# A change to a kernel

A Trainium2 kernel in raw Bass. Each change is traced through the code before it is run; then its result is given, and at the end why.

## The inputs

The reference program's inputs, by name, type and shape:

~~~text
x: float32 [4, 512, 512]
ctx_2048: float32 [4, 512, 512]
g_xattn: float32 [1]
g_ffn: float32 [1]
L0_ffn_gamma: float32 [512]
L0_ffn_beta: float32 [512]
L0_ffn_mu: float32 [512, 16, 128]
L0_ffn_scale: float32 [1]
L0_ffn_W1: float32 [16, 512, 128]
L0_ffn_b1: float32 [16, 128]
L0_ffn_W2: float32 [16, 128, 512]
L0_ffn_b2: float32 [16, 512]
~~~

## The kernel

This version passes the check below. Parts that the changes do not touch are left out, as marked.

~~~python
from contextlib import ExitStack
import concourse.bass as bass
from concourse import mybir
ALU = mybir.AluOpType
ACT = mybir.ActivationFunctionType
AX_X = mybir.AxisListType.X
F32 = mybir.dt.float32
F32R = mybir.dt.float32r
F16 = mybir.dt.float16
BF16 = mybir.dt.bfloat16
I32 = mybir.dt.int32
P = 128
FP8_MAX = 448.0
ACT_EPS, W_EPS = 1e-4, 1e-6
LN_EPS, L2_EPS = 1e-5, 1e-12
EXP_MASK = 0x7F800000
UNIT = 2.0 ** 13
LOGIT_ROOM = 60.0
def flamingo_block(nc, x, ctx_w, g_xattn, g_ffn, gamma, beta, mu, scale, w1, b1, w2, b2, out):
    B, N, D = x.shape
    _, E, S = mu.shape
    H = w1.shape[2]
    KD = D // P
    NT = N // P
    G = 4
    NG = E // G
    W = G * S
# ... lines 28 to 31 left out
    mu_dram = mu.rearrange("(k p) e s -> p k (e s)", p=P)
# ... lines 33 to 35 left out
    with ExitStack() as es:
        def sb(name, shape, dt=F32):
            return es.enter_context(nc.sbuf_tensor(name, shape, dt))
        def sem(name):
            return es.enter_context(nc.semaphore(name))
        acc = [es.enter_context(nc.psum_tensor(f"acc{t}", [P, D], F32)) for t in range(NT)]
        ps_l = es.enter_context(nc.psum_tensor("ps_l", [P, N], F32))
        ps_zh = es.enter_context(nc.psum_tensor("ps_zh", [P, N], F32))
        ps_t = es.enter_context(nc.psum_tensor("ps_t", [P, N], F32))
        ps_y = es.enter_context(nc.psum_tensor("ps_y", [P, N], F32))
        ident = sb("ident", [P, P])
        ident16 = sb("ident16", [P, P], BF16)
        gx = sb("gx", [P, 1])
        gf = sb("gf", [P, 1])
        sc_in = sb("sc_in", [P, 1])
# ... lines 51 to 56 left out
        gam = sb("gam", [P, D])
        bet = sb("bet", [P, D])
# ... lines 59 to 63 left out
        mu_norm = sb("mu_norm", [P, 2, E])
        w1_hi = sb("w1_hi", [P, KD, E * H], F16)
        w1_lo = sb("w1_lo", [P, KD, E * H], F16)
        w1_max = sb("w1_max", [P, KD])
        w1_unit = sb("w1_unit", [P, 5])
# ... lines 69 to 87 left out
        eT = sb("eT", [P, G, N])
        den = sb("den", [P, G])
        rden = sb("rden", [P, G])
        hn = sb("hn", [P, G, H])
        mass = sb("mass", [P, 2 * NT, E])
        mass_sum = sb("mass_sum", [P, NT, E])
        z_row = sb("z_row", [P, NT])
        z_inv = sb("z_inv", [P, NT])
        with nc.sbuf_tensor("prod", [P, 2, D], F32) as prod:
            pass
        massT_hi = sb("massT_hi", [E, N], F32R)
        massT_lo = sb("massT_lo", [E, N], F32R)
        b2_raw, diag, ones = prod[0:E, 0, :], prod[:, 1, 0:2 * P].rearrange("p (a c) -> p a c", c=P), hn[:, 0, :]
        with nc.sbuf_tensor("mu_raw", [P, KD, E * S], F32) as mu_raw, nc.sbuf_tensor("w1_raw", [P, KD, E * H], F32) as w1_raw:
            pass
        e_hi = sb("e_hi", [P, G, NT, S], F32R)
        e_lo = sb("e_lo", [P, G, NT, S], F32R)
        y_hi = sb("y_hi", [P, NT, W], F32R)
        y_lo = sb("y_lo", [P, NT, W], F32R)
        eT_hi = sb("eT_hi", [P, G, N], F32R)
        eT_lo = sb("eT_lo", [P, G, N], F32R)
        h_hi = sb("h_hi", [P, G, H], F32R)
        h_lo = sb("h_lo", [P, G, H], F32R)
        z_hi = sb("z_hi", [P, N], F32R)
        z_lo = sb("z_lo", [P, N], F32R)
        last = sb("last", [P, NT, D])
        x1_dram = nc.dram_tensor("x1_dram", [B * N, D], F32, kind="Internal").ap()
        consts_in, b2_in, b1_in = sem("consts_in"), sem("b2_in"), sem("b1_in")
        mu_in = [sem(f"mu_in{i}") for i in range(KD)]
        w1_in = [sem(f"w1_in{i}") for i in range(KD)]
# ... lines 118 to 124 left out
        tanh_done, dve_small, dve_w1 = sem("tanh_done"), sem("dve_small"), sem("dve_w1")
        mu_squared, mu_summed, mu_clamped, mu_rooted = sem("mu_squared"), sem("mu_summed"), sem("mu_clamped"), sem("mu_rooted")
        mu_diag, mu_spread, mu_scaled, mu_hi_done, mu_lo_done = sem("mu_diag"), sem("mu_spread"), sem("mu_scaled"), sem("mu_hi_done"), sem("mu_lo_done")
        w1_all_max, w1_hi_done, w1_lo_done = sem("w1_all_max"), sem("w1_hi_done"), sem("w1_lo_done")
# ... lines 129 to 131 left out
        q_done, q_turned, q_copied = sem("q_done"), sem("q_turned"), sem("q_copied")
        prod_done, prod_scaled, prod_added = sem("prod_done"), sem("prod_scaled"), sem("prod_added")
        var1_done, rstd1_done, var2_done, rstd2_done = sem("var1_done"), sem("rstd1_done"), sem("var2_done"), sem("rstd2_done")
        ln_done, affine_done, squares_done, l2_done = sem("ln_done"), sem("affine_done"), sem("squares_done"), sem("l2_done")
        rl2_done, unit_done, unit_turned, uT_hi_done, uT_lo_done = (sem("rl2_done"), sem("unit_done"), sem("unit_turned"),
                                                                    sem("uT_hi_done"), sem("uT_lo_done"))
        dve_early, dve_link, pool_early, pool_link = sem("dve_early"), sem("dve_link"), sem("pool_early"), sem("pool_link")
# ... lines 139 to 151 left out
        EARLY_BANKS = (ps_y, ps_l, ps_zh, ps_t)
        FIRST_Q = 3 * NT
        class Chain:
            def __init__(self, engine, semaphore, start=0):
                self.engine, self.semaphore, self.start, self.count = engine, semaphore, start, 0
            def then(self, instruction):
                self.count += 1
                instruction.then_inc(self.semaphore, 1)
                self.engine.wait_ge(self.semaphore, self.start + self.count)
# ... lines 161 to 166 left out
        def flat(ap):
            return ap.rearrange("p a b -> p (a b)")
        def nth(b, t):
            return b * NT + t
        def nth_product(b, t, kb):
            return b * (NT * KD) + ((t // 2) * 2 * KD + 2 * kb + t % 2)
# ... lines 173 to 179 left out
        def _(sp):
            def load_ctx(b, t, n, later):
                if later:
                    sp.wait_ge(q_done, n - 1)
                sp.dma_start(work[:, t % 2, 0, :], ctx_rows[bass.ds((b % B) * N + t * P, P), :]).then_inc(ctx_in[t % 2], 16)
            def load_x(b, t):
                sp.dma_start(x1[:, t, :], x_rows[bass.ds((b % B) * N + t * P, P), :]).then_inc(x_in[t], 16)
            def store_x1(b, t):
                sp.wait_ge(prod_added, nth_product(b, t, KD - 1) + 1)
                sp.dma_start(x1_dram[bass.ds(b * N + t * P, P), :], x1[:, t, :]).then_inc(x1_stored[t], 16)
            def load_b1(n, g):
                if n is not None:
                    sp.wait_ge(hb_done, n)
                sp.dma_start(b1_bc[:, :], b1_flat[bass.ds(g * W, W)].partition_broadcast(P)).then_inc(b1_in, 16)
            def outputs(b):
                for t in range(NT):
                    sp.wait_ge(out_written[t], (b + 1) * 16)
                    hold(sp)
                    sp.wait_ge(x1_stored[t], b * 16 + 16)
                    sp.dma_start(last[:, t, :], x1_dram[bass.ds(b * N + t * P, P), :]).then_inc(last_in[t], 16)
                for t in range(NT):
                    sp.wait_ge(out_ready, nth(b, t) + 1)
                    sp.dma_start(out_rows[bass.ds(b * N + t * P, P), :], last[:, t, :]).then_inc(out_written[t], 16)
            for t in range(NT):
# ... lines 204 to 219 stand in the diff
            sp.wait_ge(unit_turned, NT)
            for t in range(NT):
                load_ctx(1, t, 2 * NT + t, True)
                sp.wait_ge(x1_stored[t], 16)
                load_x(1, t)
            with sp.Fori(0, B - 1) as b:
                load_b1(b * NG + 1, 1)
                load_b1(b * NG + 2, 2)
# ... lines 228 to 232 left out
                sp.wait_ge(unit_turned, nth(b + 1, NT - 1) + 1)
                n = b * (2 * NT) + (FIRST_Q + NT)
                load_ctx(b + 2, 0, n, True)
                load_ctx(b + 2, 1, n + 1, True)
                for t in range(NT):
                    sp.wait_ge(x1_stored[t], b * 16 + 32)
# ... lines 239 to 246 left out
            for t in range(NT):
                sp.wait_ge(out_written[t], 16 * B + 16)
        @block.gpsimd
        def _(pool):
# ... lines 251 to 255 left out
            def root(b, t, col_in, waits, col_out, exponent, done):
                w = t % 2
                pool.wait_ge(waits, nth(b, t) + 1)
                src = stat[:, w, 7:8] if col_in is None else norm[:, w, col_in:col_in + 1]
                nc.gpsimd.tensor_tensor(norm[:, w, col_out:col_out + 1], src, exponent, ALU.pow).then_inc(done, 1)
            def x_rstd(b, t):
                root(b, t, None, x_var_done, 0, mhalf[:, 0:1], x_rstd_done)
            def rstd1(b, t):
                root(b, t, None, var1_done, 1, mhalf[:, 0:1], rstd1_done)
            def rstd2(b, t):
                root(b, t, None, var2_done, 2, mhalf[:, 0:1], rstd2_done)
            def l2(b, t):
                root(b, t, 3, squares_done, 4, half[:, :], l2_done)
            def round_(n, w, link, first=False):
# ... lines 270 to 274 left out
                nc.gpsimd.tensor_tensor(q16[:, w, :], a, m, ALU.subtract).then_inc(q_done, 1)
            def add(b, t, kb):
                pool.wait_ge(prod_scaled, nth_product(b, t, kb) + 1)
                nc.gpsimd.tensor_tensor(x1[:, t, :], x1[:, t, :], prod[:, t % 2, :], ALU.add).then_inc(prod_added, 1)
            def affine(b, t, link):
                y = work[:, t % 2, 0, :]
                pool.wait_ge(ln_done, nth(b, t) + 1)
                link.then(nc.gpsimd.tensor_tensor(y, y, gam[:, :], ALU.mult))
                nc.gpsimd.tensor_tensor(y, y, bet[:, :], ALU.add).then_inc(affine_done, 1)
# ... lines 284 to 286 left out
            def split_w2(b, e):
# ... lines 288 to 291 left out
                nc.gpsimd.tensor_scalar(w2_hi[:, s, :], w2_raw[:, :], 1.0, 1.0, ALU.mult, ALU.mult).then_inc(w2_half, 1)
                pool.wait_ge(w2_half, i + 1)
                nc.gpsimd.tensor_tensor(w2_lo[:, s, :], w2_raw[:, :], w2_hi[:, s, :].bitcast(F32), ALU.subtract).then_inc(w2_split, 1)
                pool.wait_ge(w2_split, i + 1)
                load_w2(b, (e + 1) % E)
            c = Chain(pool, pool_const)
            c.then(nc.gpsimd.memset(mhalf[:, :], -0.5))
            c.then(nc.gpsimd.memset(half[:, :], 0.5))
            c.then(nc.gpsimd.memset(ident[:, :], 0.0))
            c.then(nc.gpsimd.affine_select(out=ident[:, :], in_=ident[:, :], compare_op=ALU.not_equal, fill=1.0,
                                           base=0, pattern=[[-1, P]], channel_multiplier=1))
            c.then(nc.gpsimd.tensor_copy(ident16[:, :], ident[:, :]))
            nc.gpsimd.memset(ones, 1.0).then_inc(ones_done, 1)
            load_w2(0, 0)
            link = Chain(pool, pool_early)
            for t in range(0, NT, 2):
                for i in (t, t + 1):
                    reduce_weights(0, i)
                for i in (t, t + 1):
                    round_(i, i % 2, link, first=(i < 2))
            for t in range(0, NT, 2):
                for i in (t, t + 1):
                    x_rstd(0, i)
                for i in (t, t + 1):
# ... lines 316 to 333 stand in the diff
                for i in (t, t + 1):
                    round_(2 * NT + i, i % 2, link)
            def batch(b, aside):
                link = Chain(pool, pool_link, b * POOL_LINKS)
                n_x, n_w = b * (2 * NT) + FIRST_Q, b * (2 * NT) + (FIRST_Q + NT)
                if not aside:
                    for e in range(E):
                        split_w2(b, e)
# ... lines 342 to 352 left out
                add(b + 1, 0, 0)
# ... lines 354 to 411 left out
        def _(act):
            def scale_blocks(n, w):
                act.wait_ge(q_scale_done, n + 1)
                a = work[:, w, 0, :]
                for kb in range(KD):
                    cols = slice(kb * P, (kb + 1) * P)
                    ins = nc.scalar.activation(a[:, cols], a[:, cols], ACT.Copy, scale=quant[:, w, kb:kb + 1])
                ins.then_inc(q_scaled, 1)
            def keep_w(n, t, bank):
                act.wait_ge(q_turned, n + 1)
                nc.scalar.activation(wT[:, :, t * P:(t + 1) * P], by_block(banks16(bank)), ACT.Copy).then_inc(q_copied, 1)
            def keep_x(n, t, bank):
                act.wait_ge(q_turned, n + 1)
                nc.scalar.activation(qT[:, t, :, :], by_block(banks16(bank)), ACT.Copy).then_inc(q_copied, 1)
            def squares(b, t):
# ... lines 427 to 429 left out
            def unit(b, t):
# ... lines 431 to 433 left out
            def keep_u(b, t, par, bank):
                act.wait_ge(unit_turned, nth(b, t) + 1)
                hold(act)
                nc.scalar.activation(u_view(uT_hi, par, t), by_block(bank[:, :]), ACT.Copy).then_inc(uT_hi_done, 1)
# ... lines 438 to 444 left out
            def split_y(i, j, par):
                act.wait_ge(y_done, i + j + 1)
                hold(act)
                nc.scalar.activation(y_hi[:, j, :], ps_y[:, :], ACT.Copy, scale=y_scale[:, bass.ds(par * NT + j, 1)]).then_inc(y_hi_done, 1)
            def split_e(i, j):
                act.wait_ge(t_done, i + j + 1)
                nc.scalar.activation(e_hi[:, j, :, :], ps_t[:, :].rearrange("p (t s) -> p t s", s=S), ACT.Copy).then_inc(e_hi_done, 1)
            def split_z(i, j):
                act.wait_ge(z_done, i + j + 1)
                nc.scalar.activation(z_hi[:, :], ps_zh[:, :], ACT.Copy).then_inc(z_hi_done, 1)
            def group(b, g, follows, par, aside):
# ... lines 456 to 458 left out
                nc.scalar.activation(hn[:, :, :], hn[:, :, :], ACT.Gelu).then_inc(gelu_done, 1)
# ... lines 460 to 475 left out
            def batch(b, follows):
                n_x, n_w = b * (2 * NT) + FIRST_Q, b * (2 * NT) + (FIRST_Q + NT)
                this, after = b % 2, (b + 1) % 2
                def aside(g, at):
# ... lines 480 to 512 left out
                    elif at == (2, "z2"):
                        unit(b + 1, 2)
                        unit(b + 1, 3)
                    elif at == (2, "y2"):
                        keep_u(b + 1, 2, after, ps_l)
                    elif at == (2, "e2"):
                        keep_u(b + 1, 3, after, ps_y)
                    elif at == (3, "z0"):
                        scale_blocks(n_w, 0)
                        scale_blocks(n_w + 1, 1)
                    elif at == (3, "y1"):
                        keep_w(n_w, 0, ps_l)
                        scale_blocks(n_w + 2, 0)
                        scale_blocks(n_w + 3, 1)
                    elif at == (3, "e1"):
                        keep_w(n_w + 1, 1, ps_y)
                    elif at == (3, "e2"):
                        keep_w(n_w + 2, 2, ps_y)
                    elif at == (3, "e3"):
                        keep_w(n_w + 3, 3, ps_l)
                for g in range(NG):
                    group(b, g, follows or g < NG - 1, after if g == NG - 1 else this, aside)
# ... lines 535 to 573 stand in the diff
        @block.vector
        def _(dve):
            def statistics(src, w, link, done):
                link.then(nc.vector.bn_stats(stat[:, w, 0:6], src))
                hold(dve)
                link.then(nc.vector.bn_aggr(stat[:, w, 6:8], stat[:, w, 0:6]))
                nc.vector.tensor_scalar(stat[:, w, 7:8], stat[:, w, 7:8], LN_EPS, None, ALU.add).then_inc(done, 1)
            def standardise(dst, src, w, col, waits, n):
                dve.wait_ge(waits, n + 1)
                return nc.vector.tensor_scalar(dst, src, stat[:, w, 6:7], norm[:, w, col:col + 1], ALU.subtract, ALU.mult)
            def w_amax(b, t):
                dve.wait_ge(ctx_in[t % 2], b * 32 + (t // 2) * 16 + 16)
                nc.vector.tensor_reduce(amax[:, t % 2, :], by_block(work[:, t % 2, 0, :]), AX_X, ALU.max,
                                        apply_absolute_value=True).then_inc(w_amax_done, 1)
            def w_scale(b, t, n, link):
                w = t % 2
                dve.wait_ge(w_amax_all, nth(b, t) + 1)
                link.then(nc.vector.tensor_scalar(w_dequant[:, :, t], amax_all[:, w, :], W_EPS, 1.0 / FP8_MAX, ALU.max, ALU.mult))
                nc.vector.reciprocal(quant[:, w, :], w_dequant[:, :, t]).then_inc(q_scale_done, 1)
# ... lines 593 to 595 left out
            def x_scale(b, t, n, link, first=False):
# ... lines 597 to 603 left out
                nc.vector.tensor_scalar(x_dequant[:, t, :], x_dequant[:, t, :], tgx[:, :], None, ALU.mult).then_inc(q_scale_done, 1)
            def step(n, w, link):
                a, m = work[:, w, 0, :], work[:, w, 1, :]
                dve.wait_ge(q_scaled, n + 1)
                link.then(nc.vector.tensor_scalar(m.bitcast(I32), a.bitcast(I32), EXP_MASK, None, ALU.bitwise_and))
                nc.vector.tensor_scalar(m, m, 2.0 ** -6, 1.5 * 2.0 ** 20, ALU.max, ALU.mult).then_inc(q_step_done, 1)
            def dequants(t, link):
                link.then(nc.vector.tensor_tensor(dequant[:, t % 2, :, :], spread(x_dequant[:, t, :], NT), w_dequant[:, :, :], ALU.mult))
            def scale_product(b, t, kb, bank, first=False):
                n, w = nth_product(b, t, kb), t % 2
                dve.wait_ge(prod_done, n + 1)
                if not first:
                    dve.wait_ge(prod_added, n - 1)
                nc.vector.tensor_tensor(by_block(prod[:, w, :]), by_block(bank[:, :]), spread(dequant[:, w, kb, :]), ALU.mult).then_inc(prod_scaled, 1)
            def stats1(b, t, link):
                dve.wait_ge(prod_added, nth_product(b, t, KD - 1) + 1)
                statistics(x1[:, t, :], t % 2, link, var1_done)
            def stats2(b, t, link):
                y = work[:, t % 2, 0, :]
                if t >= 2:
                    dve.wait_ge(unit_turned, nth(b, t) - 1)
                link.then(standardise(y, x1[:, t, :], t % 2, 1, rstd1_done, nth(b, t)))
                statistics(y, t % 2, link, var2_done)
            def layernorm(b, t):
                y = work[:, t % 2, 0, :]
                standardise(y, y, t % 2, 2, rstd2_done, nth(b, t)).then_inc(ln_done, 1)
            def rl2(b, t, par, link):
                w = t % 2
                dve.wait_ge(l2_done, nth(b, t) + 1)
                link.then(nc.vector.tensor_scalar(norm[:, w, 4:5], norm[:, w, 4:5], L2_EPS, None, ALU.max))
                link.then(nc.vector.tensor_scalar(y_scale[:, bass.ds(par * NT + t, 1)], norm[:, w, 4:5], w1_unit[:, 4:5], None, ALU.mult))
                link.then(nc.vector.reciprocal(norm[:, w, 5:6], norm[:, w, 4:5]))
                nc.vector.tensor_scalar(norm[:, w, 5:6], norm[:, w, 5:6], UNIT, None, ALU.mult).then_inc(rl2_done, 1)
            def split_u(b, t, par, bank):
                dve.wait_ge(uT_hi_done, nth(b, t) + 1)
                nc.vector.tensor_tensor(u_view(uT_lo, par, t), by_block(bank[:, :]), u_view(uT_hi, par, t), ALU.subtract).then_inc(uT_lo_done, 1)
            def split_y(i, j, par):
                dve.wait_ge(y_hi_done, i + j + 1)
                nc.vector.scalar_tensor_tensor(y_lo[:, j, :], ps_y[:, :], y_scale[:, bass.ds(par * NT + j, 1)], y_hi[:, j, :].bitcast(F32),
                                               ALU.mult, ALU.subtract).then_inc(y_lo_done, 1)
            def split_z(i, j):
                dve.wait_ge(z_hi_done, i + j + 1)
                nc.vector.tensor_tensor(z_lo[:, :], ps_zh[:, :], z_hi[:, :].bitcast(F32), ALU.subtract).then_inc(z_lo_done, 1)
            def split_eT(i, j, reused):
# ... lines 648 to 650 left out
                nc.vector.tensor_copy(eT_hi[:, j, :], eT[:, j, :]).then_inc(eT_hi_done, 1)
                dve.wait_ge(eT_hi_done, i + j + 1)
                nc.vector.tensor_tensor(eT_lo[:, j, :], eT[:, j, :], eT_hi[:, j, :].bitcast(F32), ALU.subtract).then_inc(eT_lo_done, 1)
            def split_e(i, e, j, par):
                dve.wait_ge(e_hi_done, i + j + 1)
                nc.vector.tensor_tensor(e_lo[:, j, :, :].rearrange("p t s -> p (t s)"), ps_t[:, :],
                                        e_hi[:, j, :, :].rearrange("p t s -> p (t s)").bitcast(F32), ALU.subtract).then_inc(e_lo_done, 1)
                nc.vector.tensor_reduce(mass[:, bass.ds(par * NT, NT), e + j], ps_t[:, :].rearrange("p (t s) -> p t s", s=S), AX_X,
                                        ALU.add).then_inc(e_sum_done, 1)
            def group(b, g, follows, par, aside):
# ... lines 661 to 666 left out
                nc.vector.tensor_tensor(hn[:, :, :], by_block(ps_zh[:, :]), spread(rden[:, :]), ALU.mult).then_inc(hn_done, 1)
# ... lines 668 to 690 left out
            def batch(b, follows):
# ... lines 692 to 694 left out
                def aside(g, at):
# ... lines 696 to 797 left out
                    elif at == (3, "z1"):
                        w_amax(b + 2, 2)
                        w_amax(b + 2, 3)
                    elif at == (3, "y1"):
                        w_scale(b + 2, 2, n_w + 2, link)
                        w_scale(b + 2, 3, n_w + 3, link)
                    elif at == (3, "e1"):
                        step(n_w + 2, 0, link)
                        step(n_w + 3, 1, link)
                for g in range(NG):
                    if g == NG - 1:
                        dve.wait_ge(e_sum_done, b * E + E)
                        nc.vector.tensor_copy(mass_sum[:, :, :], mass[:, bass.ds(this * NT, NT), :]).then_inc(mass_sum_done, 1)
                        nc.vector.tensor_reduce(z_row[:, :], mass[:, bass.ds(this * NT, NT), :], AX_X, ALU.add).then_inc(zr_done, 1)
                        dve.wait_ge(zr_done, b * 3 + 1)
                        nc.vector.reciprocal(z_inv[:, :], z_row[:, :]).then_inc(zr_done, 1)
                        dve.wait_ge(zr_done, b * 3 + 2)
                        nc.vector.tensor_scalar(z_inv[:, :], z_inv[:, :], tgf[:, :], None, ALU.mult).then_inc(zr_done, 1)
                    group(b, g, follows or g < NG - 1, after if g == NG - 1 else this, aside)
                assert not follows or link.count == DVE_LINKS, link.count
                dve.wait_ge(sums_done, b + 1)
                for t in range(NT):
# ... lines 820 to 827 stand in the diff
                for i in (t, t + 1):
# ... lines 829 to 834 stand in the diff
                for i in (t, t + 1):
# ... lines 836 to 845 stand in the diff
            w.then(nc.vector.tensor_scalar(w1_unit[:, 2:3], w1_unit[:, 2:3], 2.0 ** -100, 2.0 ** -14, ALU.max, ALU.mult))
# ... lines 847 to 868 stand in the diff
            s.then(nc.vector.tensor_scalar(shift[:, :], shift[:, :], LOGIT_ROOM, None, ALU.subtract))
            s.then(nc.vector.tensor_scalar(shift[:, :], shift[:, :], 0.0, -1.0, ALU.max, ALU.mult))
# ... lines 871 to 903 stand in the diff
        @block.tensor
        def _(pe):
            def three(out, terms, start=True, stop=True, check=True):
                todo = []
                for a_hi, a_lo, b_hi, b_lo in terms:
                    todo += [(a_hi, b_hi), (a_hi, b_lo), (a_lo, b_hi)]
                for n, (a, c) in enumerate(todo):
                    ins = nc.tensor.matmul(out, a, c, start=start and n == 0, stop=stop and n == len(todo) - 1,
                                           skip_group_check=not check)
                return ins
            def turn_q(n, w, bank):
                pe.wait_ge(q_done, n + 1)
                for kb in range(KD):
                    ins = nc.tensor.transpose(banks16(bank)[:, kb * P:(kb + 1) * P], q16[:, w, kb * P:(kb + 1) * P], ident16[:, :])
                ins.then_inc(q_turned, 1)
            def product(b, t, kb, bank, n_q):
                pe.wait_ge(q_copied, n_q)
                nc.tensor.matmul(bank[:, :], qT[:, t, kb, :], wT[:, kb, :], start=True, stop=True).then_inc(prod_done, 1)
            def turn_u(b, t, bank):
                pe.wait_ge(unit_done, nth(b, t) + 1)
                for kb in range(KD):
                    ins = nc.tensor.transpose(bank[:, kb * P:(kb + 1) * P], work[:, t % 2, 0, kb * P:(kb + 1) * P], ident[:, :])
                ins.then_inc(unit_turned, 1)
# ... lines 927 to 930 left out
            def logits(i, j, g, par):
                cols = bass.ds(g * W + j * S, S)
# ... lines 933 to 935 left out
            def project(i, j, g, par):
                cols = bass.ds(g * W, W)
                base = u_base(par)
                three(ps_y[:, :], [(uT_hi[:, bass.ds(base + (k * N + j * P), P)], uT_lo[:, bass.ds(base + (k * N + j * P), P)],
                                    w1_hi[:, k, cols], w1_lo[:, k, cols]) for k in range(KD)]).then_inc(y_done, 1)
            def turn(i, j):
                pe.wait_ge(exp_done, i + j + 1)
                for t in range(NT):
                    ins = nc.tensor.transpose(ps_t[:, t * P:(t + 1) * P], eT[:, j, t * P:(t + 1) * P], ident[:, :])
                ins.then_inc(t_done, 1)
            def slots(i):
                pe.wait_ge(e_lo_done, i + G)
                pe.wait_ge(y_lo_done, i + G)
                for j in range(G):
                    ins = three(ps_zh[:, j * H:(j + 1) * H], [(e_hi[:, j, t, :], e_lo[:, j, t, :], y_hi[:, t, j * H:(j + 1) * H],
                                                               y_lo[:, t, j * H:(j + 1) * H]) for t in range(NT)])
                ins.then_inc(h_done, 1)
            def combine(i, j, n):
# ... lines 954 to 958 left out
                three(ps_zh[:, :], [(h_hi[:, j, :], h_lo[:, j, :], eT_hi[:, j, :], eT_lo[:, j, :])]).then_inc(z_done, 1)
            def expand(i, j, first=False):
                pe.wait_ge(z_lo_done, i + j + 1)
                pe.wait_ge(w2_split, i + j + 1)
                for t in range(NT):
                    rows = slice(t * P, (t + 1) * P)
                    ins = three(acc[t][:, :], [(z_hi[:, rows], z_lo[:, rows], w2_hi[:, j % 2, :], w2_lo[:, j % 2, :])], start=first,
                                stop=False, check=False)
                ins.then_inc(f_done, 1)
            def batch(b, follows):
# ... lines 969 to 982 left out
                def read(g, place):
# ... lines 984 to 987 left out
                    if kind == "x":
                        pe.wait_ge(q_copied, n_x + what[1] + 1)
                    elif kind == "w":
                        pe.wait_ge(q_copied, n_w + what[1] + 1)
                    elif kind == "p":
                        pe.wait_ge(prod_scaled, nth_product(b + 1, what[1], what[2]) + 1)
                    elif kind == "u":
                        pe.wait_ge(uT_lo_done, nth(b + 1, what[1]) + 1)
                    else:
                        pe.wait_ge(mass_split, b * 2 + 2)
                def aside(g, place, i):
# ... lines 999 to 1001 left out
                    kind, bank = what[0], bank_of[place[0]]
# ... lines 1003 to 1023 left out
                    else:
                        pe.wait_ge(mass_sum_done, b + 1)
                        for t in range(NT):
                            ins = nc.tensor.transpose(ps_t[0:E, t * P:(t + 1) * P], mass_sum[:, t, :], ident[:, :])
                        ins.then_inc(mass_turned, 1)
                for g in range(NG):
# ... lines 1030 to 1035 left out
                    if more:
                        if g > 0:
                            read(g - 1, "c3")
                        else:
                            pe.wait_ge(q_copied, n_x)
                        if g == NG - 1:
                            pe.wait_ge(uT_lo_done, b * NT + 2 * NT)
# ... lines 1043 to 1049 left out
                    for j in range(G):
# ... lines 1051 to 1071 left out
                            turn(i + G, j)
                        if j + 1 == G:
                            aside(g, f"c{j}", i + G)
                        expand(i, j, first=(g == 0 and j == 0))
                        if j + 1 < G:
                            aside(g, f"b{j}", i + G)
                pe.wait_ge(mass_split, b * 2 + 2)
                for t in range(NT):
# ... lines 1080 to 1116 stand in the diff
            pe.wait_ge(w1_lo_done, KD)
            for j in range(G):
                if j >= 1:
                    pe.wait_ge(exp_done, j)
                logits(0, j, 0, 0)
                if j >= 1:
                    pe.wait_ge(y_lo_done, j)
                project(0, j, 0, 0)
# ... lines 1125 to 1137 stand in the diff
_INS = ["x", "ctx_2048", "g_xattn", "g_ffn", "L0_ffn_gamma", "L0_ffn_beta", "L0_ffn_mu", "L0_ffn_scale",
        "L0_ffn_W1", "L0_ffn_b1", "L0_ffn_W2", "L0_ffn_b2"]
def kernel(**inputs):
    import numpy as _np
    import concourse.bacc as _bacc
    from concourse import mybir as _mybir
    from concourse.bass_utils import run_bass_kernel_spmd as _run
    nc = _bacc.Bacc("TRN2", target_bir_lowering=False, num_devices=1)
# ... lines 1146 to 1154 left out
~~~

## The check

Each version is built for the chip and then run in the instruction-level simulator with its race detector on. The run must end, and the outputs must be finite and agree with the reference within bounds. A version can fail by a data race, a semaphore race, a deadlock, NaN or inf, wrong values, a read of memory that it has not written, or a refusal by the build. The simulator fills memory that was never written with NaN and refuses most reads of bytes that still belong to an earlier tile. The race detector takes semaphore waits and drains, with what follows from them, as order. Queue order serves between TensorE's matmuls and transposes, except in the row-tile case below; on another engine it does not order a compute instruction's write after an earlier compute instruction's read, whatever the distance. It also counts as data races, when nothing orders them, two engines on one PSUM bank and 32-partition quadrant, reads included; two matmuls from different row tiles of one tiling mode into one bank and quadrant; and two Pool instructions in which different Q7 cores both read or both write the same 16 partitions, the cores being counted from each operand's start partition. A wait on an engine's compute instruction covers its earlier compute instructions. Most reads of SBUF or PSUM bytes last written under another tensor's name are refused, padding included.

## Change 1, to the kernel above

~~~diff
--- before.py
+++ after.py
@@ -204,16 +204,18 @@
                 sp.sem_inc(out_written[t], 16)
             for t in range(2):
                 load_ctx(0, t, t, False)
+            for dst, src in ((gx, g_xattn), (gf, g_ffn), (sc_in, scale), (gam, gamma), (bet, beta)):
+                sp.dma_start(dst[:, :], src.partition_broadcast(P)).then_inc(consts_in, 16)
             for t in range(NT):
                 load_x(0, t)
-            for dst, src in ((gx, g_xattn), (gf, g_ffn), (sc_in, scale), (gam, gamma), (bet, beta)):
-                sp.dma_start(dst[:, :], src.partition_broadcast(P)).then_inc(consts_in, 16)
+            sp.dma_start(mu_raw[:, 0, :], mu_dram[:, 0]).then_inc(mu_in[0], 16)
+            for t in range(2, NT):
+                load_ctx(0, t, t, True)
+            for k in range(1, KD):
+                sp.dma_start(mu_raw[:, k, :], mu_dram[:, k]).then_inc(mu_in[k], 16)
             for k in range(KD):
-                sp.dma_start(mu_raw[:, k, :], mu_dram[:, k]).then_inc(mu_in[k], 16)
                 sp.dma_start(w1_raw[:, k, :].rearrange("p (c h) -> p c h", h=H), w1_dram[:, k]).then_inc(w1_in[k], 16)
             sp.dma_start(b2_raw, b2).then_inc(b2_in, 16)
-            for t in range(2, NT):
-                load_ctx(0, t, t, True)
             load_b1(None, 0)
             for t in range(NT):
                 store_x1(0, t)
@@ -316,18 +318,36 @@
                     round_(NT + i, i % 2, link)
             pool.wait_ge(dve_w1, KD + 1)
             nc.gpsimd.partition_all_reduce(w1_unit[:, 1:2], w1_unit[:, 0:1], P, bass.bass_isa.ReduceOp.max).then_inc(w1_all_max, 1)
+            for kb in (0, 1):
+                for i in (0, 1):
+                    add(0, i, kb)
             pool.wait_ge(mu_clamped, 1)
             nc.gpsimd.tensor_tensor(mu_norm[:, 1, :], mu_norm[:, 0, :], mhalf[:, :], ALU.pow).then_inc(mu_rooted, 1)
-            for k in range(KD):
+            for kb in (2, 3):
+                for i in (0, 1):
+                    add(0, i, kb)
+            def both(stage, t):
+                stage(0, t)
+                stage(0, t + 1)
+            def low_mu(k):
                 pool.wait_ge(mu_hi_done, k + 1)
                 nc.gpsimd.tensor_tensor(mu_lo[:, k, :], mu_raw[:, k, :], mu_hi[:, k, :], ALU.subtract).then_inc(mu_lo_done, 1)
-            for t in range(0, NT, 2):
-                for kb in range(KD):
-                    for i in (t, t + 1):
-                        add(0, i, kb)
-                for stage in (rstd1, rstd2, lambda b, i: affine(b, i, link), l2):
-                    for i in (t, t + 1):
-                        stage(0, i)
+            both(rstd1, 0)
+            both(lambda b, i: add(b, i, 0), 2)
+            both(lambda b, i: add(b, i, 1), 2)
+            both(rstd2, 0)
+            both(lambda b, i: add(b, i, 2), 2)
+            both(lambda b, i: affine(b, i, link), 0)
+            both(lambda b, i: add(b, i, 3), 2)
+            both(rstd1, 2)
+            both(l2, 0)
+            low_mu(0)
+            both(rstd2, 2)
+            low_mu(1)
+            both(lambda b, i: affine(b, i, link), 2)
+            low_mu(2)
+            both(l2, 2)
+            low_mu(3)
             for t in range(0, NT, 2):
                 for i in (t, t + 1):
                     reduce_weights(1, i)
@@ -535,39 +555,56 @@
             act.wait_ge(consts_in, 16 * 5)
             nc.scalar.activation(tgx[:, :], gx[:, :], ACT.Tanh).then_inc(tanh_done, 1)
             nc.scalar.activation(tgf[:, :], gf[:, :], ACT.Tanh).then_inc(tanh_done, 1)
-            for n in range(0, 2 * NT, 2):
+            for k in range(KD):
+                n = 2 * k
                 keep = keep_w if n < NT else keep_x
                 scale_blocks(n, 0)
                 scale_blocks(n + 1, 1)
                 keep(n, n % NT, ps_t)
                 keep(n + 1, n % NT + 1, ps_y)
-            for k in range(KD):
                 act.wait_ge(mu_in[k], 16)
                 if k >= 1:
                     act.wait_ge(mu_summed, k)
                 nc.scalar.activation(flat(eT[:, :, :]), mu_raw[:, k, :], ACT.Square).then_inc(mu_squared, 1)
-            for k in range(KD):
+            def high_w1(k):
                 act.wait_ge(w1_in[k], 16)
                 if k == 0:
                     act.wait_ge(dve_w1, W1_LINKS)
                 nc.scalar.activation(w1_hi[:, k, :], w1_raw[:, k, :], ACT.Copy, scale=w1_unit[:, 3:4]).then_inc(w1_hi_done, 1)
+            def high_mu(k):
                 act.wait_ge(mu_scaled, k + 1)
                 nc.scalar.activation(mu_hi[:, k, :], mu_raw[:, k, :], ACT.Copy).then_inc(mu_hi_done, 1)
-            for t in range(0, NT, 2):
-                for stage in (squares, unit):
-                    for i in (t, t + 1):
-                        stage(0, i)
-                keep_u(0, t, 0, ps_t)
-                keep_u(0, t + 1, 0, ps_y)
+            def both(stage, t):
+                stage(0, t)
+                stage(0, t + 1)
+            high_w1(0)
+            high_w1(1)
+            high_mu(0)
+            high_w1(2)
+            high_mu(1)
+            both(squares, 0)
+            high_mu(2)
+            both(unit, 0)
+            high_w1(3)
+            keep_u(0, 0, 0, ps_t)
+            keep_u(0, 1, 0, ps_y)
+            high_mu(3)
+            both(squares, 2)
+            both(unit, 2)
+            keep_u(0, 2, 0, ps_l)
+            keep_u(0, 3, 0, ps_zh)
             for j in range(G):
                 exp(0, j, False)
                 split_y(0, j, 0)
+                if j % 2 == 1:
+                    scale_blocks(2 * NT + j - 1, 0)
+                    scale_blocks(2 * NT + j, 1)
+                if j == 2:
+                    keep_w(2 * NT, 0, acc[0])
+                    keep_w(2 * NT + 1, 1, acc[1])
                 split_e(0, j)
-            for n in range(2 * NT, 3 * NT, 2):
-                scale_blocks(n, 0)
-                scale_blocks(n + 1, 1)
-                keep_w(n, n % NT, ps_l)
-                keep_w(n + 1, n % NT + 1, ps_y)
+            keep_w(2 * NT + 2, 2, acc[2])
+            keep_w(2 * NT + 3, 3, acc[3])
             with act.Fori(0, B - 1) as b:
                 batch(b, True)
             batch(B - 1, False)
@@ -820,8 +857,25 @@
                     dve.wait_ge(last_in[t], b * 16 + 16)
                     nc.vector.scalar_tensor_tensor(last[:, t, :], acc[t][:, :], z_inv[:, t:t + 1], last[:, t, :], ALU.mult,
                                                    ALU.add).then_inc(out_ready, 1)
-            link = Chain(dve, dve_early)
-            dve.wait_ge(tanh_done, 2)
+            link, w = Chain(dve, dve_early), Chain(dve, dve_w1)
+            def w1_largest(k):
+                dve.wait_ge(w1_in[k], 16)
+                w.then(nc.vector.tensor_reduce(w1_max[:, k:k + 1], w1_raw[:, k, :], AX_X, ALU.max, apply_absolute_value=True))
+            def both(stage, t):
+                stage(0, t)
+                stage(0, t + 1)
+            def products(t, kb):
+                for i in (t, t + 1):
+                    scale_product(0, i, kb, EARLY_BANKS[(2 * kb + i % 2) % 4], first=(i < 2 and kb == 0))
+            def scale_mu(k):
+                for i in range(NT):
+                    cols = slice(i * W, (i + 1) * W)
+                    ins = nc.vector.tensor_tensor(mu_raw[:, k, cols], mu_raw[:, k, cols], acc[i][:, :], ALU.mult)
+                ins.then_inc(mu_scaled, 1)
+            def low_w1(k):
+                dve.wait_ge(w1_hi_done, k + 1)
+                nc.vector.scalar_tensor_tensor(w1_lo[:, k, :], w1_raw[:, k, :], w1_unit[:, 3:4], w1_hi[:, k, :], ALU.mult,
+                                               ALU.subtract).then_inc(w1_lo_done, 1)
             for t in range(0, NT, 2):
                 for i in (t, t + 1):
                     w_amax(0, i)
@@ -829,6 +883,7 @@
                     w_scale(0, i, i, link)
                 for i in (t, t + 1):
                     step(i, i % 2, link)
+            dve.wait_ge(tanh_done, 2)
             for t in range(0, NT, 2):
                 for i in (t, t + 1):
                     x_stats(0, i, link)
@@ -836,10 +891,8 @@
                     x_scale(0, i, NT + i, link)
                 for i in (t, t + 1):
                     step(NT + i, i % 2, link)
-            w = Chain(dve, dve_w1)
-            for k in range(KD):
-                dve.wait_ge(w1_in[k], 16)
-                w.then(nc.vector.tensor_reduce(w1_max[:, k:k + 1], w1_raw[:, k, :], AX_X, ALU.max, apply_absolute_value=True))
+                w1_largest(t)
+                w1_largest(t + 1)
             w.then(nc.vector.tensor_reduce(w1_unit[:, 0:1], w1_max[:, :], AX_X, ALU.max))
             dve.wait_ge(w1_all_max, 1)
             w.then(nc.vector.tensor_scalar(w1_unit[:, 2:3].bitcast(I32), w1_unit[:, 1:2].bitcast(I32), EXP_MASK, None, ALU.bitwise_and))
@@ -847,22 +900,6 @@
             w.then(nc.vector.reciprocal(w1_unit[:, 3:4], w1_unit[:, 2:3]))
             w.then(nc.vector.tensor_scalar(w1_unit[:, 4:5], w1_unit[:, 2:3], 1.0 / UNIT, None, ALU.mult))
             assert w.count == W1_LINKS
-            dve.wait_ge(mu_summed, KD)
-            nc.vector.tensor_scalar(mu_norm[:, 0, :], ps_l[:, 0:E], L2_EPS * L2_EPS, None, ALU.max).then_inc(mu_clamped, 1)
-            dve.wait_ge(mu_rooted, 1)
-            for e in range(E):
-                if e >= 2:
-                    dve.wait_ge(mu_spread, e - 1)
-                nc.vector.tensor_scalar(diag[:, e % 2, :], ident[:, :], mu_norm[:, 1, e:e + 1], UNIT, ALU.mult, ALU.mult).then_inc(mu_diag, 1)
-            dve.wait_ge(mu_spread, E)
-            for k in range(KD):
-                for i in range(NT):
-                    cols = slice(i * W, (i + 1) * W)
-                    ins = nc.vector.tensor_tensor(mu_raw[:, k, cols], mu_raw[:, k, cols], acc[i][:, :], ALU.mult)
-                ins.then_inc(mu_scaled, 1)
-                dve.wait_ge(w1_hi_done, k + 1)
-                nc.vector.scalar_tensor_tensor(w1_lo[:, k, :], w1_raw[:, k, :], w1_unit[:, 3:4], w1_hi[:, k, :], ALU.mult,
-                                               ALU.subtract).then_inc(w1_lo_done, 1)
             s = Chain(dve, dve_small)
             s.then(nc.vector.tensor_scalar(logit_scale[:, :], sc_in[:, :], 1.0 / (UNIT * UNIT), None, ALU.mult))
             s.then(nc.vector.tensor_reduce(shift[:, :], sc_in[:, :], AX_X, ALU.max, apply_absolute_value=True))
@@ -871,33 +908,58 @@
             dve.wait_ge(b2_in, 16)
             s.then(nc.vector.tensor_copy(b2_hi[:, :], b2_raw))
             s.then(nc.vector.tensor_tensor(b2_lo[:, :], b2_raw, b2_hi[:, :].bitcast(F32), ALU.subtract))
-            for t in range(0, NT, 2):
-                for i in (t, t + 1):
-                    dequants(i, link)
-                for kb in range(KD):
-                    for i in (t, t + 1):
-                        scale_product(0, i, kb, EARLY_BANKS[(2 * kb + i % 2) % 4], first=(i < 2 and kb == 0))
-                for i in (t, t + 1):
-                    stats1(0, i, link)
-                for i in (t, t + 1):
-                    stats2(0, i, link)
-                for i in (t, t + 1):
-                    layernorm(0, i)
-                for i in (t, t + 1):
-                    rl2(0, i, 0, link)
-                split_u(0, t, 0, ps_t)
-                split_u(0, t + 1, 0, ps_y)
+            dequants(0, link)
+            dequants(1, link)
+            products(0, 0)
+            products(0, 1)
+            dve.wait_ge(mu_summed, KD)
+            nc.vector.tensor_scalar(mu_norm[:, 0, :], acc[0][:, 0:E], L2_EPS * L2_EPS, None, ALU.max).then_inc(mu_clamped, 1)
+            products(0, 2)
+            products(0, 3)
+            dve.wait_ge(mu_rooted, 1)
+            for e in range(E):
+                if e >= 2:
+                    dve.wait_ge(mu_spread, e - 1)
+                nc.vector.tensor_scalar(diag[:, e % 2, :], ident[:, :], mu_norm[:, 1, e:e + 1], UNIT, ALU.mult, ALU.mult).then_inc(mu_diag, 1)
+            both(lambda b, i: stats1(b, i, link), 0)
+            dequants(2, link)
+            dequants(3, link)
+            products(2, 0)
+            dve.wait_ge(mu_spread, E)
+            scale_mu(0)
+            products(2, 1)
+            both(lambda b, i: stats2(b, i, link), 0)
+            products(2, 2)
+            scale_mu(1)
+            both(layernorm, 0)
+            products(2, 3)
+            scale_mu(2)
+            both(lambda b, i: stats1(b, i, link), 2)
+            scale_mu(3)
+            both(lambda b, i: rl2(b, i, 0, link), 0)
+            split_u(0, 0, 0, ps_t)
+            split_u(0, 1, 0, ps_y)
+            both(lambda b, i: stats2(b, i, link), 2)
+            low_w1(0)
+            both(layernorm, 2)
+            low_w1(1)
+            low_w1(2)
+            both(lambda b, i: rl2(b, i, 0, link), 2)
+            split_u(0, 2, 0, ps_l)
+            split_u(0, 3, 0, ps_zh)
+            low_w1(3)
             for j in range(G):
                 split_y(0, j, 0)
+                for i in (j // 2 * 2, j // 2 * 2 + 1):
+                    if j % 2 == 0:
+                        w_amax(1, i)
+                    else:
+                        w_scale(1, i, 2 * NT + i, link)
                 split_eT(0, j, False)
+                if j % 2 == 1:
+                    step(2 * NT + j - 1, 0, link)
+                    step(2 * NT + j, 1, link)
                 split_e(0, 0, j, 0)
-            for t in range(0, NT, 2):
-                for i in (t, t + 1):
-                    w_amax(1, i)
-                for i in (t, t + 1):
-                    w_scale(1, i, 2 * NT + i, link)
-                for i in (t, t + 1):
-                    step(2 * NT + i, i % 2, link)
             with dve.Fori(0, B - 1) as b:
                 batch(b, True)
             batch(B - 1, False)
@@ -1080,37 +1142,41 @@
                     rows = slice(t * P, (t + 1) * P)
                     ins = three(acc[t][:, :], [(massT_hi[:, rows], massT_lo[:, rows], b2_hi[:, :], b2_lo[:, :])], start=False, check=False)
                 ins.then_inc(sums_done, 1)
+            def early_product(i, kb):
+                at = nth_product(0, i, kb)
+                if at >= 4:
+                    pe.wait_ge(prod_scaled, at - 3)
+                product(0, i, kb, EARLY_BANKS[(2 * kb + i % 2) % 4], 2 * NT)
             pe.wait_ge(pool_const, 5)
-            for n in range(2 * NT):
-                if n >= 2:
-                    pe.wait_ge(q_copied, n - 1)
-                turn_q(n, n % 2, (ps_t, ps_y)[n % 2])
             pe.wait_ge(ones_done, 1)
             for k in range(KD):
+                for n in (2 * k, 2 * k + 1):
+                    if n >= 2:
+                        pe.wait_ge(q_copied, n - 1)
+                    turn_q(n, n % 2, (ps_t, ps_y)[n % 2])
+                if k == KD - 1:
+                    pe.wait_ge(q_copied, 2 * NT)
+                    pe.wait_ge(dve_small, 6)
+                    for kb in (0, 1):
+                        early_product(0, kb)
+                        early_product(1, kb)
                 pe.wait_ge(mu_squared, k + 1)
                 for e in range(E):
-                    ins = nc.tensor.matmul(ps_l[:, e:e + 1], flat(eT[:, :, :])[:, e * S:(e + 1) * S], ones[:, 0:1], start=(k == 0 and e == 0),
+                    ins = nc.tensor.matmul(acc[0][:, e:e + 1], flat(eT[:, :, :])[:, e * S:(e + 1) * S], ones[:, 0:1], start=(k == 0 and e == 0),
                                            stop=(k == KD - 1), skip_group_check=True)
                 ins.then_inc(mu_summed, 1)
+            for kb in (2, 3):
+                early_product(0, kb)
+                early_product(1, kb)
             for e in range(E):
                 pe.wait_ge(mu_diag, e + 1)
                 nc.tensor.matmul(acc[e // G][:, e % G * S:(e % G + 1) * S], ones, diag[:, e % 2, :], start=True, stop=True).then_inc(mu_spread, 1)
-            pe.wait_ge(dve_small, 6)
-            pe.wait_ge(mu_scaled, KD)
-            for t in range(0, NT, 2):
-                for kb in range(KD):
-                    for i in (t, t + 1):
-                        at = nth_product(0, i, kb)
-                        if at >= 4:
-                            pe.wait_ge(prod_scaled, at - 3)
-                        else:
-                            pe.wait_ge(q_copied, 2 * NT)
-                        if t and kb < 2:
-                            pe.wait_ge(uT_lo_done, t)
-                        product(0, i, kb, EARLY_BANKS[(2 * kb + i % 2) % 4], 2 * NT)
-                for i in (t, t + 1):
-                    pe.wait_ge(prod_scaled, nth_product(0, t + 1, KD - 1) + 1)
-                    turn_u(0, i, (ps_t, ps_y)[i % 2])
+            for kb in range(KD):
+                early_product(2, kb)
+                early_product(3, kb)
+            pe.wait_ge(prod_scaled, NT * KD)
+            for t, bank in enumerate((ps_t, ps_y, ps_l, ps_zh)):
+                turn_u(0, t, bank)
             pe.sem_inc(f_done, 2)
             pe.wait_ge(uT_lo_done, NT)
             pe.wait_ge(mu_lo_done, KD)
@@ -1125,13 +1191,11 @@
                 if j >= 1:
                     pe.wait_ge(e_sum_done, j)
                 turn(0, j)
+                if j >= 2:
+                    for n in (2 * j - 4, 2 * j - 3):
+                        turn_q(2 * NT + n, n % 2, acc[n])
             pe.wait_ge(exp_done, G)
             pe.wait_ge(y_lo_done, G)
-            for n in range(2 * NT, 3 * NT):
-                if n >= 2 * NT + 2:
-                    pe.wait_ge(q_copied, n - 1)
-                turn_q(n, n % 2, (ps_l, ps_y)[n % 2])
-            pe.wait_ge(q_copied, 3 * NT)
             with pe.Fori(0, B - 1) as b:
                 batch(b, True)
             batch(B - 1, False)
~~~

### Trace

1. Hunks in order.
 - SP: the constants move ahead of `x1`. `mu_raw[:, 0]` stays ahead of context rows 2 and 3. The other `mu_raw` blocks, then `w1_raw`, then `b2_raw`, follow. Semaphores: `consts_in`, `mu_in`, `ctx_in`, `w1_in`, `b2_in`.
 - Pool: `add` on `x1` and `prod` is interleaved with the `mu_norm` root, `mu_lo` and the rstd/affine/l2 stages of tokens 0,1 and 2,3. Semaphores: `prod_added`, `mu_rooted`, `mu_lo_done`.
 - ACT: the mu squares join the quantisation loop. `high_w1`, `high_mu`, `squares`, `unit` and `keep_u` are interleaved, with tokens 2,3 now in `ps_l`, `ps_zh`. The next batch's weights are kept from `acc[0..3]`.
 - DVE: helpers are added; `w1_largest` comes earlier; the mu clamp reads `acc[0]`; the `diag` writes come after `products(0, 3)`; `scale_mu`, `low_w1` and the next batch's context steps are interleaved.
 - PE: `early_product` is added; the mu sums go to `acc[0]`; spreads sit between products; `turn_u` uses four banks; `turn_q` goes to `acc[n]`.

2. SP: can it block before something others need? `load_ctx(0, 2, 2, True)` waits `q_done >= 1` and row 3 waits `q_done >= 2`. Both come from rounding rows 0 and 1, loaded first. ACT's first trip (k=0) needs `mu_in[0]`, issued before those waits. Blocks 1 to 3 and `w1_raw` follow rows 2 and 3, which need no later load. No cycle on the printed lines.

3. PE/ACT quantisation loop. Trip k=0 turns n=0,1, then sums mu block 0 after `mu_squared >= 1`. ACT at k=1 scales and keeps n=2,3, then waits `mu_summed >= 1` before rewriting `eT`. At k=3 PE waits `q_copied >= 8` and `dve_small >= 6`, then issues four products. The small chain on DVE follows the `w1` chain, which needs `w1_all_max`; Pool issues that after its rounds, upon `dve_w1 >= 5`. None of this waits for a product. It closes.

4. The sum in `acc[0]`: does a spread matmul overwrite it before the clamp reads it? The first spread waits `mu_diag >= 1`; the diag write waits `mu_rooted`, which waits `mu_clamped`. The clamp waits `mu_summed >= 4`. Ordered both ways.

5. Early products, n = `nth_product(0, t, kb)`. For t=0,1 n is 2kb + t, so 0 to 7; for t=2,3 it is 8 to 15. Banks cycle `ps_y, ps_l, ps_zh, ps_t`. From n=4 PE waits `prod_scaled >= n-3`, so the previous user of the bank has been read. The first use of `ps_y` and `ps_t` follows `q_copied >= 8`. Banks are sound.

6. `prod` slots. DVE writes `prod[:, t % 2, :]`; Pool's `add` reads the whole slot:
 `nc.gpsimd.tensor_tensor(x1[:, t, :], x1[:, t, :], prod[:, t % 2, :], ALU.add).then_inc(prod_added, 1)`.
 For n >= 1 `scale_product` waits `prod_added >= n-1`. n=6 waits 5 adds, n=7 waits 6, so add 5, the last reader of slot 1, is done before product 7 is written. The rotation itself is sound.

7. The aliases of `prod`: `b2_raw, diag, ones = prod[0:E, 0, :], prod[:, 1, 0:2 * P]...`. So `diag` is the first 256 columns of slot 1. `b2_raw` is consumed in the small chain, and that chain waits on its own last read before `products(0, 0)`. That alias closes. In the old order `diag` was finished (`mu_spread >= E`) before any product was written. Now the products come first, so the question is who reads slot 1 when `diag` is written.

8. DVE in order:
 - `products(0, 3)`: n=6 into slot 0, n=7 into slot 1, each raising `prod_scaled`.
 - `dve.wait_ge(mu_rooted, 1)`.
 - e=0: writes `diag[:, 0, :]`, that is `prod[:, 1, 0:128]`, with no further wait.
 - e=1: writes `prod[:, 1, 128:256]`, also with no wait, since `if e >= 2` guards only later trips.

 Pool in order: adds n=0..3; wait `mu_clamped`; the root raising `mu_rooted`; then adds n=4..7 from `for kb in (2, 3)`. Add 7 is `add(0, 1, 3)`: it waits `prod_scaled >= 8` and then reads all of slot 1.

9. Does any wait put add 7 before the diag writes? `mu_rooted` is raised before add 4, so it covers adds 0 to 3 only. The strongest `prod_added` wait DVE has met is 6, at n=7, covering adds 0 to 5. The next is in `stats1(0, 0)`, `prod_added >= 7`, after all the diag writes; `stats1(0, 1)` asks for 8 later still. For e=2 the wait is `mu_spread >= 1`, from a PE matmul that waits on `mu_diag` and `prod_scaled`, never on `prod_added`. No chain passes through add 7.

10. Could the opposite order hold, diag after add 7 by timing? Add 7 starts only when product 7 completes, and add 6 stands before it on Pool. DVE can issue the diag write as soon as product 7 is issued, because `mu_rooted` was necessarily raised earlier: n=6 needs `prod_added >= 5`, which follows the root. So the write of 128 columns falls beside, or ahead of, a Pool read of the same bytes. Nothing orders them on any schedule. If the diag lands first, `x1` for token 1 also takes diagonal values in place of product values.

11. The other edge of the alias: product 9 (token 3, kb=0) rewrites slot 1 before DVE's `mu_spread >= E` wait. Its `prod_done >= 10` comes from a PE matmul issued after all the spreads, and a wait on an engine's compute instruction covers its earlier compute instructions. That side closes.

12. Remaining places, briefly. `stats2` for t=2,3 waits `unit_turned >= 1, 2` before rewriting `work`. Pool's second `rstd1` overwrites `norm` column 1 after `var2_done` covered its reader. `scale_mu` reads `acc` after `mu_spread >= E`. `turn_u` waits `prod_scaled >= 16`, which frees the four banks. Following the Pool, ACT, DVE and PE waits through `low_mu(3)` and `low_w1(3)` shows no cycle: each wait is met by an instruction that stands behind none of its own successors. `turn_q` into `acc[n]` at j=2,3 comes after `mu_lo_done >= KD`, which follows every `scale_mu`. The left-out bodies of `round_`, `squares` and `unit` are not relied on.

13. Weighing. The deadlock candidates close, the new PSUM banks are ordered, and the operands are legal forms already in use. One fault remains, and it is certain on every schedule: DVE's diag writes for e=0 and e=1 into `prod[:, 1, 0:256]` against Pool's `add(0, 1, 3)` read of `prod[:, 1, :]`. It occurs in the prologue, before any output can be compared. Wrong values for token 1 are a possible consequence, ranked behind it. The forecast is a data race on SBUF.

Verdict before the run: it fails with a data race (chance of passing: 4 in 100).

### Result

The version failed with a data race.

~~~text
RaceCondition: Single-core race (core 0)
WRITE(prod) without proper synchronization with prior op WRITE(prod) which is DVE instruction #86, but this WRITE is only synchronized with DVE instructions through #84.
Prior Instruction I-2092 : DVE TensorTensor wait:S[prod_added]>=6 out=[dt.float32@prod_set+512:[[1024, 128], [1, 512]]] in=[dt.float32@ps_t_set:[[512, 128], [1, 512]], dt.float32@dequant_set+28:[[32, 128], [1, 4], [0, 128]]] op=AluOpType.mult  update:S[prod_scaled]++1
Current Instruction I-2094 : DVE TensorScalarPtr wait:S[mu_rooted]>=1 out=[dt.float32@prod_set+512:[[1024, 128], [1, 128]]] in=[dt.float32@ident_set:[[128, 128], [1, 128]], dt.float32@mu_norm_set+16:[[32, 128], [1, 1]], 8192] op0=AluOpType.mult reverse0=False op1=AluOpType.mult reverse1=False apply_transpose=False is_tensor_scalar_addr=False is_scalar_tensor_tensor=False is_tensor_tensor_scan=False negate_second_output=False  update:S[mu_diag]++1
~~~

## Trying a fix

Steps 8 and 9 found it. I-2092 is product 7 filling slot 1, I-2094 the e=0 `diag` write. `prod_added` >= 6 covers DVE only through product 5, #84; product 7 is #86. Waiting for eight adds before `diag` orders both product 7 and its Pool read.

~~~diff
--- before.py
+++ after.py
@@ -918,4 +918,5 @@
             products(0, 3)
             dve.wait_ge(mu_rooted, 1)
+            dve.wait_ge(prod_added, 2 * KD)
             for e in range(E):
                 if e >= 2:
~~~

Add 7 itself waits `prod_scaled` >= 8, so eight adds cover the write of product 7 and the read of slot 1 before either unguarded `diag` write. Pool needs only the root and products 4 to 7, all ahead of the new wait, so no cycle arises. Add 8 follows the wait through product 8, so the count is safe. A later fault hidden by this one, perhaps resting on left-out lines, is the main remaining risk. Chance of passing: 82 in 100.

The patched version passed the check.

The run confirms that the wait closes the fault in the simulator; the patched version was not run on a chip. It cures: eight adds cover product 7 and Pool's read of slot 1, and no smaller count covers add 7. It gives up the overlap of the `diag` writes with add 6, which reads slot 0, and with add 7, which is the race itself; the wait for six adds at product 7 already put adds 0 to 5 before them. Moving the `diag` loop behind `stats1(0, 1)`, which already waits for eight adds, would also order them.

## Why change 1 failed

By the check, semaphore waits and drains, with what follows from them, make order; DVE's own queue order did not serve between these two writes. Before the change the `diag` writes and `mu_spread >= E` stood before every product.

A chip could be harmed too: `add(0, 1, 3)` still has to read slot 1, and the Trainium skill's architecture page calls unsynchronised concurrent access to the same memory a real hazard. Not run on a chip.

The trace in hindsight. Steps 7 to 9 decided it: the alias of `diag` with slot 1, and the last `prod_added` wait of 6. The trace paired the `diag` write with Pool's read in add 7; the message names product 7's own DVE write, which the trace did not test against `diag`. The same alias makes both pairs, and the wait in the patched version orders both.

Step 6 is false in "For n >= 1 `scale_product` waits": `first=(i < 2 and kb == 0)` exempts n=0 and n=1, so the wait begins at n=2. The slip changes nothing, since a wait for zero adds orders nothing.

Step 12's "shows no cycle" passes through `squares`, `unit` and `round_`, whose bodies are wholly or partly left out, so its "are not relied on" is false. The passing run of the patched version settles that doubt for the simulator, along with the banks and the `acc[0]` sum.

To carry over. When a reordering moves writes to a scratch view behind the first use of the buffer it aliases, list every write and read of those bytes still pending, the same engine's own earlier write included, and find what orders each; where a compute instruction is one of the pair, that is a semaphore wait, a drain, what follows from them, or queue order where both are TensorE matmuls or transposes that are not in different row tiles of one tiling mode.
